# A change to a kernel

A Trainium2 kernel in Tile for eight cores. Each change is traced through the code before it is run; then its result is given, and at the end why.

## The kernel

This version passes the check below. Parts that the changes do not touch are left out, as marked.

~~~python
import math
from contextlib import ExitStack
import ml_dtypes
import numpy as np
import concourse.bass as bass
from concourse import mybir
BF = mybir.dt.bfloat16
F32 = mybir.dt.float32
U32 = mybir.dt.uint32
I32 = mybir.dt.int32
A = mybir.AluOpType
AF = mybir.ActivationFunctionType
AX = mybir.AxisListType
# ... lines 14 to 25 left out
def kernel(tc, ins, outs):
    nc = tc.nc
    out = outs[0]
    V, S, G, T, SP = nc.vector, nc.scalar, nc.gpsimd, nc.tensor, nc.sync
# ... lines 30 to 38 left out
    tie_r = np.stack([np.ones(2048), np.ones(2048), -(ids // 64) * 64 * eps, -(ids % 64) * eps])
    tie_l = np.zeros((8, 4, 256))
    for r in range(8):
        own = np.concatenate([ids[128 * r : 128 * r + 128], ids[1024 + 128 * r : 1152 + 128 * r]])
        tie_l[r] = np.stack([(own // 64) * 64 * eps, (own % 64) * eps, np.ones(256), np.ones(256)])
# ... lines 44 to 47 left out
    sb = es.enter_context(tc.sbuf_pool(name="sb", bufs=1))
    wk = es.enter_context(tc.sbuf_pool(name="wk", bufs=2))
    ps = es.enter_context(tc.psum_pool(name="ps", bufs=1))
    def t_(shape, dt, name):
        return sb.tile(shape, dt, name=name)
    def big(shape, dt=F32):
        return ps.tile(shape, dt, name="big", bufs=2)
    def sm(shape, dt=F32):
        return ps.tile(shape, dt, name="sm", bufs=4)
    pid = SP.partition_id()
    X = t_([128, 3, 128], BF, "X")
    V.memset(X[:, 2, :], 0.0)
# ... lines 60 to 64 left out
    for i in range(2):
        SP.dma_start(out=X[:, i, :], in_=xd[0, bass.ds(pid * 128 + 1024 * i, 128), :])
    SP.dma_start(out=X[0:1, 2, :], in_=xd[0, bass.ds((pid * 128 + 2047) % 2048, 1), :])
    SP.dma_start(out=X[1:2, 2, :], in_=xd[0, bass.ds(pid * 128 + 1023, 1), :])
# ... lines 69 to 71 left out
    G.dma_start(out=cols[:, 4:5], in_=ins["L0_attn_time_mix"][0, 0, :].rearrange("(p o) -> p o", o=1))
    G.dma_start(out=cols[:, 2:3], in_=ins["L0_attn_time_decay"][:, :])
    S.dma_start(out=WA[:, 0, :], in_=ins["L0_attn_Wk"][:, :])
    S.dma_start(out=WA[:, 1, :], in_=ins["L0_attn_Wv"][:, :])
    G.dma_start(out=WA[:, 2, :], in_=ins["L0_attn_Wr"][:, :])
    G.dma_start(out=WA[:, 3, :], in_=ins["L0_attn_Wo"][:, :])
    G.dma_start(out=cols[:, 3:4], in_=ins["L0_attn_time_first"][:, :])
# ... lines 79 to 82 left out
    V.memset(B1[:].bitcast(U32), 0)
# ... lines 84 to 102 left out
    SP.dma_start(out=wmod[:, 1, :], in_=ins["L1_wmod"][:, :])
    WQ = t_([16, 4, 128], BF, "WQ")
    for i, n in enumerate(("Wq", "Wk", "Wv")):
        SP.dma_start(out=WQ[:, i, :], in_=ins["L1_attn_" + n][:, :])
    SP.dma_start(out=WQ[0:8, 3, :], in_=ins["L1_ffn_router_w"][:, :])
    bqc = t_([128, 1], BF, "bqc")
    V.memset(bqc[:], 0.0)
    for g in range(4):
        SP.dma_start(
            out=bqc[32 * g : 32 * g + 8, :],
            in_=ins["L1_attn_bq"][8 * (g % 2) : 8 * (g % 2) + 8].rearrange("(p o) -> p o", o=1),
        )
    BV = t_([128, 16], BF, "BV")
    V.memset(BV[:], 0.0)
    SP.dma_start(out=BV[0:1, :], in_=ins["L1_attn_bv"][:].rearrange("(o e) -> o e", o=1))
    ones = t_([128, 256], BF, "ones")
    V.memset(ones[:], 1.0)
    ident = t_([128, 128], BF, "ident")
    G.affine_select(
        out=ident[:], in_=ones[:, 0:128], pattern=[[1, 128]], base=0, channel_multiplier=-1,
        compare_op=A.is_equal, fill=0.0,
    )
    jrow = t_([128, 128], F32, "jrow")
    G.iota(jrow[:], pattern=[[1, 128]], base=1, channel_multiplier=0, allow_small_or_imprecise_dtypes=True)
    ebase = t_([128, 2, 8], F32, "ebase")
# ... lines 128 to 133 stand in the diff
    scb = t_([128, 2, 128], BF, "scb")
    modT = t_([128, 12], F32, "modT")
    gaB = t_([128, 4, 128], F32, "gaB")
    gs = t_([128, 4, 128], F32, "gs")
    addc = t_([128, 6], F32, "addc")
    V.memset(addc[:], 0.0)
    V.memset(addc[:, 1:5:3], 1.0)
    def modulation(l):
        c_, o_ = cols[:, l : l + 1], sc_f[:, l : l + 1]
        if l == 0:
            S.activation(th[:], cols[:, 0:2], AF.Tanh, scale=0.5)
        V.scalar_tensor_tensor(out=sc[:, l : l + 1], in0=th[:, l : l + 1], scalar=1.0, in1=c_, op0=A.add, op1=A.mult)
        V.scalar_tensor_tensor(out=o_, in0=th[:, l : l + 1], scalar=1.0, in1=c_, op0=A.add, op1=A.mult)
        pm = sm([128, 6])
        for i in range(6):
            T.matmul(pm[:, i : i + 1], lhsT=wmod[:, l, i * 128 : (i + 1) * 128], rhs=sc[:, l : l + 1], start=True, stop=True)
        V.scalar_tensor_tensor(out=modT[:, 6 * l : 6 * l + 6], in0=pm[:], scalar=0.5, in1=addc[:], op0=A.mult, op1=A.add)
    def gates_pe(l):
        V.tensor_scalar(out=scb[:, l, :], in0=ones[:, 0:128], scalar1=sc_f[:, l : l + 1], scalar2=None, op0=A.mult)
        pg = sm([128, 2, 128])
        for i in range(2):
            T.matmul(pg[:, i, :], lhsT=scb[:, l, :], rhs=wmod[:, l, 256 + 384 * i : 384 + 384 * i], start=True, stop=True)
        return pg
    def gates(l, pg, i):
        v_, g_, o_ = pg[:, i, :], gs[:, 2 * l + i, :], gaB[:, 2 * l + i, :]
        V.tensor_scalar(out=g_, in0=v_, scalar1=0.0, scalar2=2.0, op0=A.is_ge, op1=A.mult)
        V.tensor_scalar(out=g_, in0=g_, scalar1=-1.0, scalar2=None, op0=A.add)
        V.scalar_tensor_tensor(out=o_, in0=v_, scalar=0.5, in1=g_, op0=A.mult, op1=A.mult)
        V.scalar_tensor_tensor(out=o_, in0=o_, scalar=0.25, in1=g_, op0=A.max, op1=A.mult)
# ... lines 163 to 173 left out
    def ln_stats(xt, n, act=False):
# ... lines 175 to 180 left out
        V.tensor_scalar(out=rs[:, 0:n], in0=mv[:, 0:n, 1], scalar1=1e-5, scalar2=None, op0=A.add)
# ... lines 182 to 184 left out
        else:
            G.tensor_tensor(out=rs[:, 0:n], in0=rs[:, 0:n], in1=nhalf[:, 0:n], op=A.pow)
# ... lines 187 to 191 left out
    def ln_T(xt, ci, si, out):
        xh = ln_stats(xt, 1)
        pt = sm([128, 128], BF)
        T.transpose(pt[:], xh[:, 0, :], ident[:])
        V.tensor_scalar(out=out, in0=pt[:], scalar1=modT[:, ci : ci + 1], scalar2=modT[:, si : si + 1],
                        op0=A.mult, op1=A.add)
    def warm(n):
        pd = big([128, 512])
        for _ in range(n):
# ... lines 201 to 207 left out
    pg0 = gates_pe(0)
# ... lines 209 to 212 left out
    def part(i0, i1, p):
        for i in range(i0, i1):
            V.bn_stats(out=st[0:p, i, :], in_=X[0:p, i, :])
            V.bn_aggr(out=mv[0:p, i, :], in_=st[0:p, i, :])
        V.tensor_scalar(out=rs[0:p, i0:i1], in0=mv[0:p, i0:i1, 1], scalar1=1e-5, scalar2=None, op0=A.add)
        S.activation(rs[0:p, i0:i1], rs[0:p, i0:i1], AF.Ln)
        S.activation(rs[0:p, i0:i1], rs[0:p, i0:i1], AF.Exp, scale=-0.5)
    def norm(i0, i1, p):
        for i in range(i0, i1):
            V.tensor_scalar(out=xh[0:p, i, :], in0=X[0:p, i, :], scalar1=mv[0:p, i, 0:1], scalar2=rs[0:p, i : i + 1],
                            op0=A.subtract, op1=A.mult)
    part(0, 2, 128)
    V.tensor_copy(out=mixc[:, 0:1], in_=cols[:, 4:5])
    V.tensor_scalar(out=mixc[:, 1:2], in0=cols[:, 4:5], scalar1=-1.0, scalar2=1.0, op0=A.mult, op1=A.add)
    part(2, 3, 2)
    S.activation(ntd[:], cols[:, 2:3], AF.Exp)
    V.tensor_scalar(out=ntd[:], in0=ntd[:], scalar1=-1.0, scalar2=None, op0=A.mult)
    pw = sm([128, 4, 128], BF)
    for i in range(4):
        T.transpose(pw[:, i, :], WA[:, i, :], ident[:])
# ... lines 233 to 239 left out
    pt = sm([128, 3, 128], BF)
    for i in range(2):
        T.transpose(pt[:, i, :], xh[:, i, :], ident[:])
    T.transpose(pt[:, 2, 0:2], xh[0:2, 2, :], ident[0:2, 0:2])
    hT = t_([128, 2, 129], BF, "hT0")
    V.tensor_scalar(out=hT[:, :, 1:129], in0=pt[:, 0:2, :], scalar1=modT[:, 1:2], scalar2=modT[:, 0:1],
                    op0=A.mult, op1=A.add)
    V.tensor_scalar(out=hT[:, :, 0], in0=pt[:, 2, 0:2], scalar1=modT[:, 1:2], scalar2=modT[:, 0:1],
                    op0=A.mult, op1=A.add)
    V.tensor_scalar(out=hT[:, 0, 0:1], in0=hT[:, 0, 0:1], scalar1=tab[:, 0:1], scalar2=None, op0=A.mult)
    kvr = []
    for i in range(3):
        p = sm([128, 2, 128])
        T.matmul(p[:], lhsT=WTm[:, 2 * i, :], rhs=hT[:, :, 1:129], start=True, stop=False)
        T.matmul(p[:], lhsT=WTm[:, 2 * i + 1, :], rhs=hT[:, :, 0:128], start=False, stop=True)
        kvr.append(p)
    warm(14)
    V.tensor_scalar(out=dcy[:, :, 1:129], in0=ones[:].rearrange("p (i f) -> p i f", i=2), scalar1=dec0[:, 1:2],
                    scalar2=None, op0=A.mult)
    gates(0, pg0, 0)
    kk = kkp[:, :, :, 1:129]
    S.activation(kk[:, 0], kvr[0][:], AF.Exp)
    V.tensor_scalar(out=kk[:, 0], in0=kk[:, 0], scalar1=E60, scalar2=None, op0=A.min)
    V.tensor_tensor(out=kk[:, 1], in0=kk[:, 0], in1=kvr[1][:], op=A.mult)
# ... lines 264 to 266 left out
        V.tensor_tensor_scan(out=inc[:, k].rearrange("p i f -> p (i f)"), data0=dcy[:].rearrange("p i f -> p (i f)"),
                             data1=kkp[:, k].rearrange("p i f -> p (i f)"), initial=0.0, op0=A.mult, op1=A.add)
    V.tensor_copy(out=esend[:], in_=inc[:, :, :, 128])
# ... lines 270 to 276 left out
    V.tensor_scalar(out=er[:], in0=er[:], scalar1=1e18, scalar2=1.0, op0=A.min, op1=A.add)
    loc = t_([128, 2, 2, 128], F32, "loc")
    for k in range(2):
        V.scalar_tensor_tensor(out=loc[:, k, :, :], in0=kk[:, k], scalar=uu[:, 0:1], in1=inc[:, k, :, 0:128],
                               op0=A.mult, op1=A.add)
    S.activation(er[:], er[:], AF.Ln)
    S.activation(er[:], er[:], AF.Exp, scale=-1.0)
    V.tensor_scalar(out=loc[:, 0, :, :], in0=loc[:, 0, :, :], scalar1=1e-9, scalar2=None, op0=A.add)
    decr = t_([128, 2, 128], F32, "decr")
    V.scalar_tensor_tensor(out=loc[:, 1, :, :], in0=loc[:, 1, :, :], scalar=1e-11, in1=er[:], op0=A.mult, op1=A.mult)
    V.scalar_tensor_tensor(out=decr[:], in0=dec0[:, 0:128].unsqueeze(1).to_broadcast([128, 2, 128]), scalar=1e-11,
                           in1=er[:], op0=A.mult, op1=A.mult)
    V.tensor_tensor(out=WoT[:], in0=pw[:, 3, :], in1=gaB[:, 0, :], op=A.mult)
    ev = t_([128, 2, 16], F32, "ev")
    V.tensor_copy(out=ev[:].rearrange("p k (i r) -> p k i r", i=2), in_=eall[:].rearrange("p r (k i) -> p k i r", k=2))
    cs = t_([128, 2, 16], F32, "cs")
    for k in range(2):
        V.tensor_tensor_scan(out=cs[:, k, :], data0=dec0[:, 128:129].to_broadcast([128, 16]), data1=ev[:, k, :],
                             initial=0.0, op0=A.mult, op1=A.add)
    cm = t_([128, 2, 2, 16], F32, "cm")
    V.tensor_tensor(out=cm[:], in0=cs[:].unsqueeze(2).to_broadcast([128, 2, 2, 16]),
                    in1=tab[:, 2:34].rearrange("p (i q) -> p i q", i=2).unsqueeze(1).to_broadcast([128, 2, 2, 16]), op=A.mult)
    car = t_([128, 2, 2], F32, "car")
    V.tensor_reduce(out=car[:], in_=cm[:], axis=AX.X, op=A.add)
# ... lines 301 to 303 left out
    po = sm([128, 2, 128])
    for i in range(2):
        V.scalar_tensor_tensor(out=den[:, i, :], in0=dec0[:, 0:128], scalar=car[:, 0, i : i + 1], in1=loc[:, 0, i, :],
                               op0=A.mult, op1=A.add)
# ... lines 308 to 310 left out
        V.scalar_tensor_tensor(out=num[:, i, :], in0=decr[:, i, :], scalar=car[:, 1, i : i + 1], in1=loc[:, 1, i, :],
                               op0=A.mult, op1=A.add)
    for i in range(2):
        V.tensor_tensor(out=rw[:, i, :], in0=num[:, i, :], in1=den[:, i, :], op=A.mult)
        T.matmul(po[:, i, :], lhsT=rw[:, i, :], rhs=WoT[:], start=True, stop=True)
    V.tensor_tensor(out=x1[:, 0, :], in0=po[:, 0, :], in1=X[:, 0, :], op=A.add)
    warm(14)
    x1_ins = V.tensor_tensor(out=x1[:, 1, :], in0=po[:, 1, :], in1=X[:, 1, :], op=A.add)
    WG = t_([128, 8, 512], BF, "WG")
    WU = t_([128, 8, 512], BF, "WU")
    WD = t_([128, 8, 4, 128], BF, "WD")
    V.tensor_copy(out=WG[:, 0, 0:1], in_=car[:, 0, 0:1])
    for a in range(0, 8, 4):
        SP.dma_start(out=WG[:, a : a + 4, :], in_=ins["L1_ffn_wg"][a : a + 4].rearrange("e d f -> d e f"))
        SP.dma_start(out=WU[:, a : a + 4, :], in_=ins["L1_ffn_wu"][a : a + 4].rearrange("e d f -> d e f"))
        SP.dma_start(
            out=WD[:, a : a + 4, :, :],
            in_=ins["L1_ffn_wd"][a : a + 4].rearrange("e (p c) d -> p e c d", c=4),
        )
    x2 = t_([128, 2, 128], F32, "x2")
    h2T = t_([128, 2, 128], BF, "h2T")
    xh = ln_stats(x1, 2, True)
    S.preload_act_table_set("gelu_and_others")
    pt = sm([128, 2, 128], BF)
    for t in range(2):
        T.transpose(pt[:, t, :], xh[:, t, :], ident[:])
    V.tensor_scalar(out=h2T[:], in0=pt[:], scalar1=modT[:, 4:5], scalar2=modT[:, 3:4], op0=A.mult, op1=A.add)
    acc = t_([128, 2, 128], F32, "acc")
# ... lines 339 to 374 stand in the diff
        py = sm([128, 128])
        for c in range(4):
            T.matmul(py[:], lhsT=gh[:, c, :], rhs=W2[:, e, c, :], start=(c == 0), stop=(c == 3))
        if e == 8:
            V.tensor_copy(out=acc[:, t, :], in_=py[:])
        else:
            V.scalar_tensor_tensor(out=acc[:, t, :], in0=py[:], scalar=gate[:, t, e : e + 1], in1=acc[:, t, :],
                                   op0=A.mult, op1=A.add)
    def l0_bias(t):
        pgt = sm([9, 128], BF)
        T.transpose(pgt[:], gateb[:, t, :], ident[:])
        gT = wk.tile([9, 128], BF, name="gT")
        V.tensor_copy(out=gT[:], in_=pgt[:])
        yield
        yield
        pb2 = sm([128, 128])
        T.matmul(pb2[:], lhsT=gT[:], rhs=B2[:], start=True, stop=True)
        V.tensor_tensor(out=acc[:, t, :], in0=pb2[:], in1=acc[:, t, :], op=A.add)
    HT = [t_([128, 8, 128], BF, f"HT{t}") for t in range(2)]
    h3T = t_([128, 2, 128], BF, "h3T")
    def l0_tail(t):
        V.tensor_tensor(out=acc[:, t, :], in0=acc[:, t, :], in1=gaB[:, 1, :], op=A.mult)
        V.tensor_tensor(out=x2[:, t, :], in0=acc[:, t, :], in1=x1[:, t, :], op=A.add)
        n = ln_part(x2[:, t, :])
        yield
        yield
        ln_norm(x2[:, t, :], n)
        yield
        pt = sm([128, 128], BF)
        T.transpose(pt[:], n[2][:], ident[:])
        V.tensor_scalar(out=h3T[:, t, :], in0=pt[:], scalar1=modT[:, 7:8], scalar2=modT[:, 6:7], op0=A.mult, op1=A.add)
        with tc.collective(replica_groups=ALL, shared_outs=[HT[t][:]], sems=1) as cc:
            n_inc = cc.remote_dma_broadcast_einops(HT[t][:], h3T[:, t, :], remote_sem=cc.sems[0], repeat="R p f -> S p R f")
            cc.wait_inc(cc.sems[0], n_inc, acquire=[HT[t][:]])
    def ln_part(x):
        st = wk.tile([128, 6], F32, name="lst")
        mv = wk.tile([128, 2], F32, name="lmv")
        rs = wk.tile([128, 1], F32, name="lrs")
        V.bn_stats(out=st[:], in_=x)
        V.bn_aggr(out=mv[:], in_=st[:])
        V.tensor_scalar(out=rs[:], in0=mv[:, 1:2], scalar1=1e-5, scalar2=None, op0=A.add)
        G.tensor_tensor(out=rs[:], in0=rs[:], in1=nhalf[:, 0:1], op=A.pow)
        return mv, rs, wk.tile([128, 128], BF, name="lxh")
    def ln_norm(x, n):
        V.tensor_scalar(out=n[2][:], in0=x, scalar1=n[0][:, 0:1], scalar2=n[1][:, 0:1], op0=A.subtract, op1=A.mult)
    def then(*gens):
        for g in gens:
            yield from g
    def step(side, n=1):
        for _ in range(n):
            next(side, None)
# ... lines 426 to 460 stand in the diff
        pg1 = gates_pe(1)
        yield
        gates(1, pg1, 0)
        yield
        gates(1, pg1, 1)
        V.tensor_scalar(out=gaBb[:], in0=gaB[:, 3, :], scalar1=1.0, scalar2=None, op0=A.mult)
        yield
        pq = sm([128, 4, 16], BF)
        for i in range(3):
            T.transpose(pq[:, i, :], WQ[:, i, :], ident[0:16, 0:16])
        T.transpose(pq[:, 3, 0:8], WQ[0:8, 3, :], ident[0:8, 0:8])
        for i in range(2):
            V.tensor_copy(
                out=stk[:, i, :].rearrange("p (a h x) -> p a h x", a=2, h=2)[:, :, :, 0:8],
                in_=pq[:, i, :].rearrange("p (h d) -> p h d", h=2).unsqueeze(1).to_broadcast([128, 2, 2, 8]),
            )
        V.tensor_copy(out=wvT[:], in_=pq[:, 2, :])
        V.tensor_copy(out=rwT[:], in_=pq[:, 3, 0:8])
        yield
        for g in range(4):
            V.tensor_scalar(out=kz[:, g : g + 1], in0=iop[:], scalar1=float(32 * g + 8), scalar2=None, op0=A.is_equal)
        V.tensor_reduce(out=kone[:], in_=kz[:], axis=AX.X, op=A.add)
        yield
        V.tensor_scalar(out=sel[:, 0:1], in0=iop[:], scalar1=7.5, scalar2=None, op0=A.is_lt)
        V.tensor_scalar(out=sel_f[:, 0:1], in0=iop[:], scalar1=31.5, scalar2=None, op0=A.is_gt)
# ... lines 486 to 491 stand in the diff
    NLB = 64
    Qs = t_([128, 2048], BF, "Qs")
    Qm = t_([128, 2048], BF, "Qm")
# ... lines 495 to 527 stand in the diff
            if g == 0:
                lb = sm([128, 128])
                T.matmul(lb[:], lhsT=Qs[rg : rg + 8, 0:128], rhs=Ks[rg : rg + 8, 0:128], start=True, stop=False)
                T.matmul(lb[:], lhsT=ident[:], rhs=tri[:], start=False, stop=True)
                V.tensor_reduce(out=LB[:, 0:1, h], in_=lb[:], axis=AX.X, op=A.max)
            j0 = 1 if g == 0 else 0
            lb = sm([128, 4, NLB])
            for j in range(j0, 4):
                i = 4 * g + j
                T.matmul(lb[:, j, :], lhsT=Qs[rg : rg + 8, 128 * i : 128 * i + 128],
                         rhs=Ks[rg : rg + 8, 0:NLB], start=True, stop=True)
            V.tensor_reduce(out=LB[:, 4 * g + j0 : 4 * g + 4, h], in_=lb[:, j0:4, :], axis=AX.X, op=A.max)
# ... lines 540 to 590 stand in the diff
        V.tensor_scalar(out=up[:, 0:n, :], in0=LB[:, 8 * t + j0 : 8 * t + 8, :], scalar1=WINDOW, scalar2=0.0,
# ... lines 592 to 611 stand in the diff
            nch = i // 4 + 1
# ... lines 613 to 619 stand in the diff
                             rhs=Ks[32 * h : 32 * h + 8, 512 * ch : 512 * ch + w], start=True, stop=not last)
                    if last:
                        T.matmul(s1[:, w - 128 : w], lhsT=ident[:], rhs=tri[:], start=False, stop=True)
                    V.tensor_reduce(out=pmx[:, h, ch : ch + 1], in_=s1[:, 0:w], axis=AX.X, op=A.max)
# ... lines 624 to 630 stand in the diff
        st_ = big([128, 2, 512])
        for h in range(2):
            rg = 32 * (2 * (j % 2) + h)
            T.matmul(st_[:, h, q0:512], lhsT=Ks[rg : rg + 9, 128 * j : 128 * j + 128],
                     rhs=Qm[rg : rg + 9, 512 * g + q0 : 512 * g + 512], start=True, stop=not diag)
# ... lines 636 to 642 stand in the diff
        for qt in range(max(0, j - 4 * g), 4):
            for h in range(2):
                T.matmul(po_[:, qt, h, :], lhsT=pT[:, h, 128 * qt : 128 * qt + 128], rhs=Vs[:, j, h, :],
                         start=(j == 0 and qt == 0 and h == 0), stop=(j == 4 * g + 3 and h == 1))
        if j == 4 * g + 3:
            rl = wk.tile([128, 4, 2, 1], F32, name="rl")
# ... lines 649 to 671 stand in the diff
                AT[t][:], att[:, 8 * t : 8 * t + 8, :], remote_sem=cc.sems[0], rearrange="R p S f -> S p R f")
            cc.wait_inc(cc.sems[0], n_inc, acquire=[AT[t][:]])
    x3 = t_([128, 2, 128], F32, "x3")
    h4T = t_([128, 2, 128], BF, "h4T")
# ... lines 676 to 683 stand in the diff
        n = ln_part(x3[:, t, :])
        yield
        yield
        ln_norm(x3[:, t, :], n)
        yield
        pt = sm([128, 128], BF)
        T.transpose(pt[:], n[2][:], ident[:])
        V.tensor_scalar(out=h4T[:, t, :], in0=pt[:], scalar1=modT[:, 10:11], scalar2=modT[:, 9:10], op0=A.mult, op1=A.add)
        yield
    def router(t):
        pl = sm([128, 8])
        T.matmul(pl[:], lhsT=h4T[:, t, :], rhs=rwT[:], start=True, stop=True)
        m4 = wk.tile([128, 8], F32, name="m4")
        ee = wk.tile([128, 8], F32, name="ee")
        s2 = wk.tile([128, 1], F32, name="s2")
        z4 = wk.tile([128, 1], F32, name="z4")
        wq = wk.tile([128, 2], F32, name="wq")
        rr = wk.tile([128, 2, 2], F32, name="rr")
        P3 = wk.tile([128, 2, 3], BF, name="P3")
        W3 = wk.tile([128, 2, 3, 8], BF, name="W3")
        V.max(out=m4[:], in_=pl[:])
        V.tensor_scalar(out=ee[:], in0=m4[:], scalar1=m4[:, 0:1], scalar2=None, op0=A.subtract)
        G.tensor_tensor(out=ee[:], in0=ebase[:, 0, :], in1=ee[:], op=A.pow)
        for s in range(2):
            V.tensor_scalar(out=oh[:, t, s, :], in0=pl[:], scalar1=m4[:, s : s + 1], scalar2=None, op0=A.is_equal)
        V.tensor_copy(out=ohb[:, t, :, 0:24].rearrange("p s (a b) -> p s a b", a=3),
                      in_=oh[:, t, :, :].unsqueeze(2).to_broadcast([128, 2, 3, 8]))
        yield
        yield
        V.tensor_reduce(out=z4[:], in_=ee[:], axis=AX.X, op=A.add)
        V.tensor_tensor(out=s2[:], in0=ee[:, 0:1], in1=ee[:, 1:2], op=A.add)
        V.scalar_tensor_tensor(out=s2[:], in0=z4[:], scalar=1e-6, in1=s2[:], op0=A.mult, op1=A.add)
        V.reciprocal(out=s2[:], in_=s2[:])
        V.tensor_scalar(out=ws[:, t, :], in0=ee[:, 0:2], scalar1=s2[:, 0:1], scalar2=None, op0=A.mult)
        V.tensor_scalar(out=wq[:], in0=ws[:, t, :], scalar1=1.0, scalar2=-1.0, op0=A.add, op1=A.add)
        V.tensor_copy(out=P3[:, :, 0], in_=wq[:])
        V.tensor_tensor(out=rr[:, 0, :], in0=wq[:], in1=P3[:, :, 0], op=A.subtract)
        V.tensor_copy(out=P3[:, :, 1], in_=rr[:, 0, :])
        V.tensor_tensor(out=P3[:, :, 2], in0=rr[:, 0, :], in1=P3[:, :, 1], op=A.subtract)
        V.tensor_tensor(out=W3[:], in0=oh[:, t, :, :].unsqueeze(2).to_broadcast([128, 2, 3, 8]),
                        in1=P3[:].unsqueeze(3).to_broadcast([128, 2, 3, 8]), op=A.mult)
        V.tensor_tensor(out=W3[:, 0], in0=W3[:, 0], in1=W3[:, 1], op=A.add)
        yield
        yield
        pwt = sm([24, 128], BF)
        T.transpose(pwt[:], W3[:, 0].rearrange("p a b -> p (a b)"), ident[:])
        wsnd = wk.tile([24, 128], BF, name="wsnd")
        V.tensor_copy(out=wsnd[:], in_=pwt[:])
        with tc.collective(replica_groups=ALL, shared_outs=[RW[t][0:24]], sems=1) as cc:
            n_inc = cc.remote_dma_broadcast_einops(RW[t][0:24], wsnd[:], remote_sem=cc.sems[0], repeat="R p f -> S p R f")
            cc.wait_inc(cc.sems[0], n_inc, acquire=[RW[t][0:24]])
        V.tensor_scalar(out=ohb[:, t, :, 32:35], in0=P3[:], scalar1=-1.0, scalar2=None, op0=A.mult)
        yield
        poh = sm([35, 2, 128], BF)
        for s in range(2):
            T.transpose(poh[:, s, :], ohb[:, t, s, 0:35], ident[:])
        V.tensor_copy(out=ohT[0:35, t, :, :], in_=poh[:])
        yield
    hh = t_([128, 8, 2, 4, 128], BF, "hh")
    def scale_wd():
        for e in range(8):
            V.tensor_tensor(out=WD[:, e], in0=WD[:, e], in1=gaBb[:].unsqueeze(1).to_broadcast([128, 4, 128]), op=A.mult)
            yield
    def l1_up(t, e):
        pg = sm([128, 4, 128])
        for c in range(4):
            T.matmul(pg[:, c, :], lhsT=WG[:, e, c::4], rhs=h4T[:, t, :], start=True, stop=True)
        sg = wk.tile([128, 4, 128], BF, name="sg", bufs=4)
        S.activation(sg[:], pg[:], AF.Silu)
        pu = sm([128, 4, 128])
# ... lines 754 to 757 left out
        else:
            ub = wk.tile([128, 4, 128], BF, name="ub16", bufs=4)
            S.activation(ub[:], pu[:], AF.Copy)
            V.tensor_tensor(out=hh[:, e, t, :, :], in0=ub[:], in1=sg[:], op=A.mult)
# ... lines 762 to 766 left out
    def rank(i, h):
        for s in range(2):
            for c in range(2):
                pr = sm([128, 512])
                T.matmul(pr[:], lhsT=ohT[:, i, s, :],
                         rhs=RW[h][:].rearrange("p r f -> p (r f)")[:, 512 * c : 512 * c + 512], start=True, stop=True)
                if h == 1 and c == 0:
                    jk = wk.tile([128, 512], BF, name="jka")
                    S.activation(jk[:], pr[:], AF.Sign, accum_out=cnt[:, i, s, 3:4])
                else:
                    k = c if h == 0 else 2
                    jk = wk.tile([128, 512], BF, name="jkv")
                    V.scalar_tensor_tensor(out=jk[:], in0=pr[:], scalar=0.0, in1=ones[:, 0:1].to_broadcast([128, 512]),
                                           op0=A.is_gt, op1=A.mult, accum_out=cnt[:, i, s, k : k + 1])
                yield
# ... lines 782 to 784 left out
    y = t_([128, 2, 128], BF, "y")
    YA = [t_([128, 8, 128], BF, f"YA{t}") for t in range(2)]
    ov = out[0, :, :].rearrange("(i r p) d -> p i r d", i=2, p=128)
    sl_ = t_([128, 2, 128], F32, "slots")
    def keep(t):
        V.tensor_reduce(out=c4[:, t], in_=cnt[:, t, :, 0:3], axis=AX.X, op=A.add)
        V.scalar_tensor_tensor(out=rk[:, t, :], in0=c4[:, t, :], scalar=2.0, in1=cnt[:, t, :, 3], op0=A.mult, op1=A.add)
        V.scalar_tensor_tensor(out=rk[:, t, :], in0=rk[:, t, :], scalar=127.5, in1=ws[:, t, :], op0=A.is_lt, op1=A.mult)
    def slots(t, yy):
        for s in range(2):
            for e in range(8):
                if e == 0:
                    V.tensor_scalar(out=sl_[:, s, :], in0=yy[:, e, :], scalar1=oh[:, t, s, e : e + 1], scalar2=None, op0=A.mult)
                else:
                    V.scalar_tensor_tensor(out=sl_[:, s, :], in0=yy[:, e, :], scalar=oh[:, t, s, e : e + 1], in1=sl_[:, s, :],
                                           op0=A.mult, op1=A.add)
                if e % 4 == 3:
                    yield
    def finish_half(t):
        with tc.collective(replica_groups=ALL, shared_outs=[YA[t][:]], sems=1) as cc:
            n_inc = cc.remote_dma_broadcast_einops(YA[t][:], y[:, t, :], remote_sem=cc.sems[0], repeat="R p f -> S p R f")
            cc.wait_inc(cc.sems[0], n_inc, acquire=[YA[t][:]])
        (SP, S)[t].dma_start(out=ov[:, t], in_=YA[t][:])
    for t in range(2):
# ... lines 809 to 853 stand in the diff
        if e > 3:
            l1_down(0, e - 4, yy0)
    en = enter_moe(1)
    for e in range(4, 8):
        step(en)
        l1_down(0, e, yy0)
    drain(en)
    rt = router(1)
    yy1 = big([128, 8, 128])
    for e in range(8):
        step(rt)
        l1_up(1, e)
        if e > 1:
            l1_down(1, e - 2, yy1)
    drain(rt)
    for e in range(6, 8):
        l1_down(1, e, yy1)
    drain(rank(1, 0))
    drain(slots(0, yy0))
    drain(rank(0, 1))
    drain(rank(1, 1))
    keep(0)
    V.scalar_tensor_tensor(out=ac[:, 0, :], in0=sl_[:, 0, :], scalar=rk[:, 0, 0:1], in1=x3[:, 0, :], op0=A.mult, op1=A.add)
    V.scalar_tensor_tensor(out=y[:, 0, :], in0=sl_[:, 1, :], scalar=rk[:, 0, 1:2], in1=ac[:, 0, :], op0=A.mult, op1=A.add)
    finish_half(0)
    keep(1)
    V.tensor_scalar(out=gw[:, 1, :], in0=oh[:, 1, 0, :], scalar1=rk[:, 1, 0:1], scalar2=None, op0=A.mult)
    V.scalar_tensor_tensor(out=gw[:, 1, :], in0=oh[:, 1, 1, :], scalar=rk[:, 1, 1:2], in1=gw[:, 1, :], op0=A.mult, op1=A.add)
    for e in range(8):
        V.scalar_tensor_tensor(out=(y if e == 7 else ac)[:, 1, :], in0=yy1[:, e, :], scalar=gw[:, 1, e : e + 1],
                               in1=(ac if e else x3)[:, 1, :], op0=A.mult, op1=A.add)
# ... lines 885 to 887 left out
~~~

## The check

Each version is built for the chip and then run in the instruction-level simulator with its race detector on. The run must end, and the outputs must be finite and agree with the reference within bounds. A version can fail by a data race, a semaphore race, a deadlock, NaN or inf, wrong values, a read of memory that it has not written, or a refusal by the build. The simulator fills memory that was never written with NaN and refuses most reads of bytes that still belong to an earlier tile. Tile gives a tile its slot at its first write; tiles of one tag take their slots in the order in which the code first writes them, while other ready work may be reordered; a deadlock over slots is found when the kernel is built. The race detector takes semaphore waits and drains, with what follows from them, as order. Queue order serves between TensorE's matmuls and transposes, except in the row-tile case below; on another engine it does not order a compute instruction's write after an earlier compute instruction's read, whatever the distance. It also counts as data races, when nothing orders them, two engines on one PSUM bank and 32-partition quadrant, reads included; two matmuls from different row tiles of one tiling mode into one bank and quadrant; and two Pool instructions in which different Q7 cores both read or both write the same 16 partitions, the cores being counted from each operand's start partition. A wait on an engine's compute instruction covers its earlier compute instructions. Most reads of SBUF or PSUM bytes last written under another tensor's name are refused, padding included.

## Change 1, to the kernel above

~~~diff
--- before.py
+++ after.py
@@ -128,6 +128,37 @@
     V.memset(ebase[:], math.e)
     nhalf = t_([128, 3], F32, "nhalf")
     V.memset(nhalf[:], -0.5)
+    ohb = t_([128, 2, 2, 39], BF, "ohb")
+    RW = [t_([39, 8, 128], BF, f"RW{t}") for t in range(2)]
+    gaBb = t_([128, 128], BF, "gaBb")
+    stk = t_([128, 2, 128], BF, "stk")
+    wvT = t_([128, 16], BF, "wvT")
+    rwT = t_([128, 8], BF, "rwT")
+    iop = t_([128, 1], F32, "iop")
+    kz = t_([128, 4], F32, "kz")
+    kone = t_([128, 1], F32, "kone")
+    sel = t_([128, 2], BF, "sel")
+    sel_f = t_([128, 2], F32, "sel_f")
+    selb = t_([128, 2, 128], BF, "selb")
+    zt = t_([128, 128], BF, "zt")
+    tri = t_([128, 128], BF, "tri")
+    triT = t_([128, 128], BF, "triT")
+    Mp = t_([128, 16, 128], BF, "Mp")
+    Vs = t_([128, 16, 2, 9], BF, "Vs")
+    bqc_f = t_([128, 1], F32, "bqc_f")
+    G.memset(stk[:], 0.0)
+    G.iota(iop[:], pattern=[[0, 1]], base=0, channel_multiplier=1, allow_small_or_imprecise_dtypes=True)
+    G.memset(zt[:], 0.0)
+    G.affine_select(out=tri[:], in_=zt[:], pattern=[[-1, 128]], base=0, channel_multiplier=1,
+                    compare_op=A.is_ge, fill=-1e30)
+    G.affine_select(out=triT[:], in_=zt[:], pattern=[[1, 128]], base=0, channel_multiplier=-1,
+                    compare_op=A.is_ge, fill=-1e30)
+    G.memset(Mp[:].bitcast(U32), 0)
+    G.memset(Vs[:, :, :, 8:9], 1.0)
+    G.memset(ohb[:], 0.0)
+    for t in range(2):
+        G.memset(RW[t][32:35, :, :], 1.0)
+        G.memset(RW[t][0:32, :, :], 0.0)
     sc_f = t_([128, 2], F32, "sc_f")
     th = t_([128, 2], F32, "th")
     sc = t_([128, 2], BF, "sc")
@@ -339,36 +370,33 @@
     gate = t_([128, 2, 9], F32, "gate")
     V.memset(gate[:, :, 8:9], 1.0)
     gateb = t_([128, 2, 9], BF, "gateb")
-    def l0_gate():
+    lg = t_([128, 2, 8], F32, "lg")
+    m8 = t_([128, 2, 8], F32, "m8")
+    msk = t_([128, 2, 8], F32, "msk")
+    zz = t_([128, 2], F32, "zz")
+    def l0_logits():
         pl = sm([128, 2, 8])
         for t in range(2):
             T.matmul(pl[:, t, :], lhsT=h2T[:, t, :], rhs=Wg[:], start=True, stop=False)
             T.matmul(pl[:, t, :], lhsT=ones[:, 0:128], rhs=BG[:], start=False, stop=True)
-        lg = wk.tile([128, 2, 8], F32, name="lg")
-        m8 = wk.tile([128, 2, 8], F32, name="m8")
-        msk = wk.tile([128, 2, 8], F32, name="msk")
-        zz = wk.tile([128, 2], F32, name="zz")
         V.tensor_copy(out=lg[:], in_=pl[:])
         for t in range(2):
             V.max(out=m8[:, t, :], in_=lg[:, t, :])
             V.tensor_scalar(out=msk[:, t, :], in0=lg[:, t, :], scalar1=m8[:, t, 1:2], scalar2=None, op0=A.is_ge)
             V.tensor_scalar(out=lg[:, t, :], in0=lg[:, t, :], scalar1=m8[:, t, 0:1], scalar2=None, op0=A.subtract)
             G.tensor_tensor(out=lg[:, t, :], in0=ebase[:, 0, :], in1=lg[:, t, :], op=A.pow)
-        yield
-        yield
-        for t in range(2):
-            V.tensor_reduce(out=zz[:, t : t + 1], in_=lg[:, t, :], axis=AX.X, op=A.add)
-            V.reciprocal(out=zz[:, t : t + 1], in_=zz[:, t : t + 1])
-            V.scalar_tensor_tensor(out=gate[:, t, 0:8], in0=lg[:, t, :], scalar=zz[:, t : t + 1], in1=msk[:, t, :],
-                                   op0=A.mult, op1=A.mult)
-        V.tensor_copy(out=gateb[:], in_=gate[:])
-        gates(0, pg0, 1)
+    def l0_gate(t):
+        V.tensor_reduce(out=zz[:, t : t + 1], in_=lg[:, t, :], axis=AX.X, op=A.add)
+        V.reciprocal(out=zz[:, t : t + 1], in_=zz[:, t : t + 1])
+        V.scalar_tensor_tensor(out=gate[:, t, 0:8], in0=lg[:, t, :], scalar=zz[:, t : t + 1], in1=msk[:, t, :],
+                               op0=A.mult, op1=A.mult)
+        V.tensor_copy(out=gateb[:, t, :], in_=gate[:, t, :])
     def l0_up(t, e):
-        ph = big([128, 4, 128])
+        ph = (sm if e % 3 == 2 else big)([128, 4, 128])
         for c in range(4):
             T.matmul(ph[:, c, :], lhsT=W1[:, e, c::4], rhs=h2T[:, t, :], start=True, stop=False)
             T.matmul(ph[:, c, :], lhsT=B1[:, e, c::4], rhs=ones[:, 0:128], start=False, stop=True)
-        gh = wk.tile([128, 4, 128], BF, name="gh", bufs=4)
+        gh = wk.tile([128, 4, 128], BF, name="gh", bufs=7)
         S.activation(gh[:], ph[:], AF.Gelu)
         return gh
     def l0_down(t, e, gh):
@@ -426,35 +454,6 @@
     def drain(side):
         for _ in side:
             pass
-    gaBb = t_([128, 128], BF, "gaBb")
-    stk = t_([128, 2, 128], BF, "stk")
-    wvT = t_([128, 16], BF, "wvT")
-    rwT = t_([128, 8], BF, "rwT")
-    iop = t_([128, 1], F32, "iop")
-    kz = t_([128, 4], F32, "kz")
-    kone = t_([128, 1], F32, "kone")
-    sel = t_([128, 2], BF, "sel")
-    sel_f = t_([128, 2], F32, "sel_f")
-    zt = t_([128, 128], BF, "zt")
-    tri = t_([128, 128], BF, "tri")
-    triT = t_([128, 128], BF, "triT")
-    Mp = t_([128, 16, 128], BF, "Mp")
-    Vs = t_([128, 16, 2, 9], BF, "Vs")
-    bqc_f = t_([128, 1], F32, "bqc_f")
-    def pool_consts():
-        G.memset(stk[:], 0.0)
-        G.iota(iop[:], pattern=[[0, 1]], base=0, channel_multiplier=1, allow_small_or_imprecise_dtypes=True)
-        G.memset(zt[:], 0.0)
-        G.affine_select(out=tri[:], in_=zt[:], pattern=[[-1, 128]], base=0, channel_multiplier=1,
-                        compare_op=A.is_ge, fill=-1e30)
-        G.affine_select(out=triT[:], in_=zt[:], pattern=[[1, 128]], base=0, channel_multiplier=-1,
-                        compare_op=A.is_ge, fill=-1e30)
-        G.memset(Mp[:].bitcast(U32), 0)
-        G.memset(Vs[:, :, :, 8:9], 1.0)
-        G.memset(ohb[:], 0.0)
-        for t in range(2):
-            G.memset(RW[t][32:35, :, :], 1.0)
-            G.memset(RW[t][0:32, :, :], 0.0)
     def prep():
         modulation(1)
         yield
@@ -486,6 +485,7 @@
         V.tensor_scalar(out=sel_f[:, 1:2], in0=iop[:], scalar1=39.5, scalar2=None, op0=A.is_lt)
         V.tensor_tensor(out=sel[:, 1:2], in0=sel_f[:, 0:1], in1=sel_f[:, 1:2], op=A.mult)
         V.tensor_copy(out=bqc_f[:], in_=bqc[:])
+        V.tensor_copy(out=selb[:], in_=sel[:].unsqueeze(2).to_broadcast([128, 2, 128]))
     RS8 = 1.0 / math.sqrt(8.0)
     SHIFT = 72.0 / RS8
     WINDOW = 148.0 / RS8
@@ -495,33 +495,33 @@
     Ks = t_([128, 2048], BF, "Ks")
     sqr = t_([128, 2, 1024], BF, "sqr")
     LB = t_([128, 16, 2], F32, "LB")
-    kmx = t_([128, 2, 2], F32, "kmx")
+    kmx = t_([128, 2, 4], F32, "kmx")
     att = t_([128, 16, 16], F32, "att")
     AT = [t_([128, 8, 16], F32, f"AT{t}") for t in range(2)]
     def put_m(src, i0, n):
         for h in range(2):
             V.tensor_copy(out=Mp[:, i0 : i0 + n, 8 + 32 * h :: 64],
                           in_=src[:, :, h : h + 1].to_broadcast([128, n, 2]))
-    def add_m(g):
-        pmt = sm([128, 512], BF)
+    def add_m(g, pmt=None):
+        if pmt is None:
+            pmt = sm([128, 512], BF)
         for j in range(4):
             T.transpose(pmt[:, 128 * j : 128 * j + 128], Mp[:, 4 * g + j, :], ident[:])
         sl = slice(512 * g, 512 * g + 512)
         V.tensor_tensor(out=Qm[:, sl], in0=pmt[:], in1=Qs[:, sl], op=A.add)
-    def kq(g, act):
-        src = HT[g // 2][:].rearrange("p r f -> p (r f)")[:, 512 * (g % 2) : 512 * (g % 2) + 512]
+    def proj(g, w):
+        pk_ = sm([128, 512])
+        T.matmul(pk_[:], lhsT=stk[:, w, :],
+                 rhs=HT[g // 2][:].rearrange("p r f -> p (r f)")[:, 512 * (g % 2) : 512 * (g % 2) + 512], start=True, stop=True)
+        return pk_
+    def put_k(g, pk_, act=False):
         sl = slice(512 * g, 512 * g + 512)
-        pk_ = sm([128, 512])
-        T.matmul(pk_[:], lhsT=stk[:, 1, :], rhs=src, start=True, stop=True)
         if act:
             S.activation(Ks[:, sl], pk_[:], AF.Identity, bias=kone[:, 0:1])
         else:
             V.tensor_scalar(out=Ks[:, sl], in0=pk_[:], scalar1=kone[:, 0:1], scalar2=None, op0=A.add)
-            yield
-        pq_ = sm([128, 512])
-        T.matmul(pq_[:], lhsT=stk[:, 0, :], rhs=src, start=True, stop=True)
-        V.tensor_scalar(out=Qs[:, sl], in0=pq_[:], scalar1=bqc_f[:, 0:1], scalar2=None, op0=A.add)
-        yield
+    def put_q(g, pq_):
+        V.tensor_scalar(out=Qs[:, 512 * g : 512 * g + 512], in0=pq_[:], scalar1=bqc_f[:, 0:1], scalar2=None, op0=A.add)
     def shift(g):
         for h in range(2):
             rg = 32 * h
@@ -540,51 +540,34 @@
         nm = wk.tile([128, 4, 2], F32, name="nm")
         V.tensor_scalar(out=nm[:], in0=LB[:, 4 * g : 4 * g + 4, :], scalar1=-1.0, scalar2=-SHIFT, op0=A.mult, op1=A.add)
         put_m(nm, 4 * g, 4)
-        yield
-        yield
-        add_m(g)
-        yield
     def values(t):
         pv_ = sm([128, 8, 16])
         for j in range(8):
             T.matmul(pv_[:, j, :], lhsT=HT[t][:, j, :], rhs=wvT[:], start=True, stop=False)
             T.matmul(pv_[:, j, :], lhsT=ones[:, 0:128], rhs=BV[:], start=False, stop=True)
         V.tensor_copy(out=Vs[:, 8 * t : 8 * t + 8, :, 0:8], in_=pv_[:].rearrange("p j (h d) -> p j h d", h=2))
-        yield
     fl = [t_([1, 1], I32, f"fl{t}") for t in range(2)]
-    def check(t):
-        sl = slice(1024 * t, 1024 * t + 1024)
-        V.tensor_tensor(out=sqr[:, 0, :], in0=Ks[:, sl], in1=Ks[:, sl], op=A.mult)
-        yield
-        V.tensor_tensor(out=sqr[:, 1, :], in0=Qs[:, sl], in1=Qs[:, sl], op=A.mult)
-        yield
-        yield
-        pn = sm([128, 2, 8, 2])
-        for w in range(2):
-            for j in range(8):
-                T.matmul(pn[:, w, j, :], lhsT=sqr[:, w, 128 * j : 128 * j + 128], rhs=sel[:], start=True, stop=True)
-        km = wk.tile([128, 2], BF, name="km")
-        qn = wk.tile([128, 8, 2], F32, name="qn")
-        V.tensor_reduce(out=kmx[:, t, :], in_=pn[:, 0, :, :].rearrange("p j h -> p h j"), axis=AX.X, op=A.max)
-        if t == 1:
-            V.tensor_tensor(out=kmx[:, 1, :], in0=kmx[:, 0, :], in1=kmx[:, 1, :], op=A.max)
-        V.tensor_scalar(out=km[:], in0=kmx[:, t, :], scalar1=1.03, scalar2=None, op0=A.mult)
-        V.tensor_copy(out=qn[:], in_=pn[:, 1])
-        yield
-        yield
-        pkm = sm([2, 128], BF)
-        T.transpose(pkm[:], km[:], ident[:])
-        kr = wk.tile([2, 1], F32, name="kr")
-        V.tensor_reduce(out=kr[:], in_=pkm[:], axis=AX.X, op=A.max)
-        dg = wk.tile([2, 2], BF, name="dg")
-        V.tensor_scalar(out=dg[:], in0=ident[0:2, 0:2], scalar1=kr[:, 0:1], scalar2=None, op0=A.mult)
-        yield
-        yield
-        pkb = sm([128, 2])
-        T.matmul(pkb[:], lhsT=ones[0:2, 0:128], rhs=dg[:], start=True, stop=True)
+    qn = t_([128, 2, 8, 2], F32, "qn")
+    def squares(g):
+        sl = slice(512 * g, 512 * g + 512)
+        o = slice(512 * (g % 2), 512 * (g % 2) + 512)
+        V.tensor_tensor(out=sqr[:, 0, o], in0=Ks[:, sl], in1=Ks[:, sl], op=A.mult)
+        V.tensor_tensor(out=sqr[:, 1, o], in0=Qs[:, sl], in1=Qs[:, sl], op=A.mult)
+    def k_norms(t, gg):
+        for h in range(2):
+            kn = sm([128, 512])
+            T.matmul(kn[:], lhsT=selb[:, h, :], rhs=sqr[:, 0, 512 * gg : 512 * gg + 512], start=True, stop=True)
+            V.tensor_reduce(out=kmx[:, h, 2 * t + gg : 2 * t + gg + 1], in_=kn[:], axis=AX.X, op=A.max)
+    def q_norms(t):
+        pn = sm([128, 8, 2])
+        for j in range(8):
+            T.matmul(pn[:, j, :], lhsT=sqr[:, 1, 128 * j : 128 * j + 128], rhs=sel[:], start=True, stop=True)
+        V.tensor_copy(out=qn[:, t], in_=pn[:])
+    bsb = [t_([128, 1], BF, f"bsb{t}") for t in range(2)]
+    def compare(t):
         kb = wk.tile([128, 2], F32, name="kb")
-        V.tensor_copy(out=kb[:], in_=pkb[:])
-        yield
+        V.tensor_reduce(out=kb[:], in_=kmx[:, :, 0 : 2 * t + 2], axis=AX.X, op=A.max)
+        V.tensor_scalar(out=kb[:], in0=kb[:], scalar1=1.03, scalar2=None, op0=A.mult)
         j0 = 1 - t
         n = 8 - j0
         up = wk.tile([128, 8, 2], F32, name="up")
@@ -592,20 +575,17 @@
                         op0=A.add, op1=A.max)
         V.tensor_tensor(out=up[:, 0:n, :], in0=up[:, 0:n, :], in1=up[:, 0:n, :], op=A.mult)
         ub = wk.tile([128, 8, 2], F32, name="ub")
-        V.tensor_tensor(out=ub[:, 0:n, :], in0=qn[:, j0:8, :], in1=kb[:].unsqueeze(1).to_broadcast([128, n, 2]), op=A.mult)
+        V.tensor_tensor(out=ub[:, 0:n, :], in0=qn[:, t, j0:8, :], in1=kb[:].unsqueeze(1).to_broadcast([128, n, 2]), op=A.mult)
         bad = wk.tile([128, 8, 2], F32, name="bad")
         V.tensor_tensor(out=bad[:, 0:n, :], in0=ub[:, 0:n, :], in1=up[:, 0:n, :], op=A.is_gt)
         bs = wk.tile([128, 1], F32, name="bs")
         V.tensor_reduce(out=bs[:], in_=bad[:, 0:n, :], axis=AX.XY, op=A.add)
-        bsb = wk.tile([128, 1], BF, name="bsb")
-        V.tensor_copy(out=bsb[:], in_=bs[:])
-        yield
-        yield
+        V.tensor_copy(out=bsb[t][:], in_=bs[:])
+    def flag(t):
         pbs = sm([1, 1])
-        T.matmul(pbs[:], lhsT=bsb[:], rhs=ones[:, 0:1], start=True, stop=True)
+        T.matmul(pbs[:], lhsT=bsb[t][:], rhs=ones[:, 0:1], start=True, stop=True)
         V.tensor_copy(out=fl[t][:], in_=pbs[:])
-        yield
-    def true_max(g):
+    def true_max(g, s1):
         tm = wk.tile([128, 4, 2], F32, name="tm")
         for j in range(4):
             i = 4 * g + j
@@ -613,7 +593,6 @@
             pmx = wk.tile([128, 2, 4], F32, name="pmx")
             for h in range(2):
                 for ch in range(nch):
-                    s1 = sm([128, 512])
                     w = min(512, 128 * (i + 1) - 512 * ch)
                     last = ch == nch - 1
                     T.matmul(s1[:, 0:w], lhsT=Qs[32 * h : 32 * h + 8, 128 * i : 128 * i + 128],
@@ -624,7 +603,7 @@
             V.tensor_reduce(out=tm[:, j, :], in_=pmx[:, :, 0:nch], axis=AX.X, op=A.max)
         V.tensor_scalar(out=tm[:], in0=tm[:], scalar1=-1.0, scalar2=None, op0=A.mult)
         put_m(tm, 4 * g, 4)
-        add_m(g)
+        add_m(g, s1[:, 0:256].bitcast(BF))
     def scores(g, j):
         q0 = max(0, j - 4 * g) * 128
         diag = j >= 4 * g
@@ -636,7 +615,7 @@
         if diag:
             for h in range(2):
                 T.matmul(st_[:, h, q0 : q0 + 128], lhsT=ident[:], rhs=triT[:], start=False, stop=True)
-        pT = wk.tile([128, 2, 512], BF, name="pT", bufs=4)
+        pT = wk.tile([128, 2, 512], BF, name="pT", bufs=7)
         S.activation(pT[:, :, q0:512], st_[:, :, q0:512], AF.Exp, scale=RS8)
         return pT
     def weigh(g, j, pT, po_):
@@ -649,23 +628,25 @@
             V.reciprocal(out=rl[:], in_=po_[:, :, :, 8:9])
             V.tensor_tensor(out=att[:, 4 * g : 4 * g + 4, :].rearrange("p q (h d) -> p q h d", h=2),
                             in0=po_[:, :, :, 0:8], in1=rl[:].to_broadcast([128, 4, 2, 8]), op=A.mult)
-    def attend(groups):
+    def attend(groups, acc=None):
         pend = []
         for g in groups:
-            po_ = sm([128, 4, 2, 9])
+            po_ = acc if acc is not None else sm([128, 4, 2, 9])
             for j in range(4 * g + 4):
                 pend.append((g, j, scores(g, j), po_))
                 if len(pend) > 2:
                     weigh(*pend.pop(0))
-                yield
+                yield g, j
         for p in pend:
             weigh(*p)
     def redo(t):
         rv = nc.values_load(fl[t][0:1, 0:1], engines=[ET.PE, ET.DVE, ET.Activation], min_val=0, max_val=4096)
         with tc.If(rv > 0):
+            s1 = sm([128, 512])
+            po_ = sm([128, 4, 2, 9])
             for g in (2 * t, 2 * t + 1):
-                true_max(g)
-                drain(attend([g]))
+                true_max(g, s1)
+                drain(attend([g], po_))
     def exchange_att(t):
         with tc.collective(replica_groups=ALL, shared_outs=[AT[t][:]], sems=1) as cc:
             n_inc = cc.remote_dma_broadcast_einops(
@@ -676,8 +657,6 @@
     oh = t_([128, 2, 2, 8], F32, "oh")
     ws = t_([128, 2, 2], F32, "ws")
     ohT = t_([39, 2, 2, 128], BF, "ohT")
-    ohb = t_([128, 2, 2, 39], BF, "ohb")
-    RW = [t_([39, 8, 128], BF, f"RW{t}") for t in range(2)]
     def enter_moe(t):
         V.tensor_tensor(out=x3[:, t, :], in0=AT[t][:].rearrange("p r f -> p (r f)"), in1=gaB[:, 2, :], op=A.mult)
         V.tensor_tensor(out=x3[:, t, :], in0=x3[:, t, :], in1=x2[:, t, :], op=A.add)
@@ -809,45 +788,94 @@
         SP.dma_start(out=RW[t][35:39, :, :], in_=tie_r_d[:, 1024 * t : 1024 * t + 1024].rearrange("p (r f) -> p r f", r=8))
     SP.dma_start(out=ohT[35:39, :, 0, :], in_=tie_l_d[bass.ds(pid * 4, 4), :].rearrange("p (t f) -> p t f", t=2))
     SP.dma_start(out=ohT[35:39, :, 1, :], in_=tie_l_d[bass.ds(pid * 4, 4), :].rearrange("p (t f) -> p t f", t=2))
-    side = then(l0_gate(), l0_bias(0), prep())
-    prev = None
+    side = then(prep())
+    pend = []
     for n, (t, e) in enumerate([(t, e) for t in range(2) for e in (8, 0, 1, 2, 3, 4, 5, 6, 7)]):
-        gh = l0_up(t, e)
-        step(side, 1 if n < 3 else 2)
-        if prev:
-            l0_down(*prev)
-        prev = (t, e, gh)
-        if n == 0:
-            pool_consts()
+        pend.append((t, e, l0_up(t, e)))
+        if n == 1:
+            l0_logits()
+        if n == 4:
+            l0_gate(0)
+            gates(0, pg0, 1)
+        if n == 6:
+            l0_gate(1)
+        if 4 < n < 9:
+            step(side)
         if n == 9:
             drain(side)
-            side = then(l0_tail(0), l0_bias(1))
+        if n >= 4 or n == 2:
+            l0_down(*pend.pop(0))
+        if n > 4 and len(pend) > 2:
+            l0_down(*pend.pop(0))
+        if n == 8:
+            b0 = l0_bias(0)
+            step(b0)
+        if n == 10:
+            drain(b0)
+            side = l0_tail(0)
+        if n > 11:
             step(side)
-    l0_down(*prev)
+        if n == 14:
+            b1 = l0_bias(1)
+            step(b1)
+        if n == 16:
+            drain(b1)
+    for p in pend:
+        l0_down(*p)
     drain(side)
     tail1 = l0_tail(1)
     step(tail1)
-    drain(kq(0, True))
+    put_k(0, proj(0, 1), True)
+    put_q(0, proj(0, 0))
     step(tail1, 2)
-    sh = shift(0)
-    step(sh)
+    put_k(1, proj(1, 1), True)
+    pq1 = proj(1, 0)
     drain(tail1)
     S.preload_act_table_set("exp_and_others")
-    drain(values(0))
-    drain(sh)
-    def run(gen, side, per):
-        for _ in gen:
-            step(side, per)
-        drain(side)
-    run(attend([0]), then(kq(1, False), shift(1)), 2)
-    run(attend([1]), then(check(0), kq(2, False), shift(2), values(1)), 3)
-    redo(0)
-    exchange_att(0)
-    run(attend([2]), then(kq(3, False), shift(3), check(1)), 2)
-    run(attend([3]), then(enter_moe(0), router(0), scale_wd(), rank(0, 0)), 2)
+    shift(0)
+    put_q(1, pq1)
+    values(0)
+    add_m(0)
+    shift(1)
+    en0 = enter_moe(0)
+    rt0 = router(0)
+    wd = scale_wd()
+    plan = {
+        (0, 1): lambda: add_m(1),
+        (1, 0): lambda: squares(0),
+        (1, 1): lambda: squares(1),
+        (1, 2): lambda: (k_norms(0, 0), put_k(2, proj(2, 1))),
+        (1, 3): lambda: (put_q(2, proj(2, 0)), k_norms(0, 1)),
+        (1, 4): lambda: q_norms(0),
+        (1, 5): lambda: shift(2),
+        (1, 6): lambda: (values(1), compare(0)),
+        (1, 7): lambda: add_m(2),
+        (2, 1): lambda: flag(0),
+        (2, 2): lambda: put_k(3, proj(3, 1)),
+        (2, 3): lambda: (redo(0), exchange_att(0)),
+        (2, 4): lambda: (put_q(3, proj(3, 0)), squares(2)),
+        (2, 6): lambda: shift(3),
+        (2, 7): lambda: (squares(3), k_norms(1, 0)),
+        (2, 8): lambda: add_m(3),
+        (2, 10): lambda: (k_norms(1, 1), q_norms(1)),
+        (3, 0): lambda: compare(1),
+        (3, 2): lambda: flag(1),
+        (3, 3): lambda: step(en0),
+        (3, 5): lambda: step(en0, 2),
+        (3, 7): lambda: step(en0),
+        (3, 8): lambda: step(rt0),
+        (3, 10): lambda: step(rt0, 2),
+        (3, 12): lambda: drain(rt0),
+    }
+    for at in attend([0, 1, 2, 3]):
+        plan.get(at, lambda: None)()
+        if at[0] == 2:
+            step(wd)
+    drain(rank(0, 0))
     redo(1)
     exchange_att(1)
     S.preload_act_table_set("silu_and_others")
+    drain(wd)
     yy0 = big([128, 8, 128])
     for e in range(8):
         l1_up(0, e)
~~~

### Trace

1. Hunks in the diff's order.
 a. Constants: `ohb`, `RW`, `gaBb`, `stk`, `Mp`, `Vs` and others are declared early, `selb` is new, and the Pool fills are issued there.
 b. L0: `l0_gate` is split into `l0_logits` and `l0_gate(t)`. `lg`, `m8`, `msk`, `zz` move to `sb`. `l0_up` takes `sm` for e%3==2. `gh` goes to 7 slots.
 c. The later declarations and `pool_consts` are removed. `prep` ends with a write of `selb`.
 d. `kq` becomes `proj`/`put_k`/`put_q`. `shift` and `values` lose their yields. `add_m` may take a PSUM operand.
 e. `check` becomes `squares`, `k_norms`, `q_norms`, `compare`, `flag`. `kmx` becomes [128,2,4]; `qn` and `bsb` become persistent.
 f. `true_max` takes one `s1`, `attend` takes `acc`, `redo` holds both. `pT` goes to 7 slots.
 g. The main L0 loop is rewritten, and attention is driven by `plan`.

2. Early fills. Does any name lose its initial write? `stk`, `iop`, `zt`, `tri`, `triT`, `Mp`, `Vs[..., 8:9]`, `ohb` and `RW[t][0:35]` are all filled, now before their readers in the code. `RW[t][35:39]` still comes by `SP.dma_start`. `tri` and `triT` read `zt` with all operands starting at partition 0, so each Q7 core reads what it wrote. `RW[t][32:35]` and `RW[t][0:32]` name disjoint partitions, so they share no byte. The remote write to `RW[t][0:24]` comes through a later collective. Closed.

3. The L0 pipeline, by hand. n=0: pend=[8]. n=1: [8,0], then logits. n=2: append 1, pop (0,8), which does the `tensor_copy` into `acc[:,0]`. n=3: [0,1,2]. n=4: append 3, `l0_gate(0)`, pop (0,0). n=5: append 4, pop 1 and, with length 3, pop 2, leaving [3,4]. n=6..17 pop one each: n=10 pops (0,7), n=11 pops (1,8), and two are left for the final loop. At most four `gh` are live against `bufs=7`.

4. Is `gate` written before its first reader? (0,0) is weighed at n=4 after `l0_gate(0)` in the same trip. (1,0) is weighed at n=12, after `l0_gate(1)` at n=6. `e == 8` needs no gate. `l0_bias(0)` starts at n=8 and ends at n=10, after the pop of (0,7) and before `l0_tail(0)` steps at n=12. `l0_bias(1)` drains at n=16, after the copy at n=11; the later adds into `acc[:,1]` commute. `l0_tail(0)` reads `gaB[:,1]` from `gates(0, pg0, 1)` at n=4. It reads `modT[:,6:8]` from `modulation(1)`, stepped at n=5. Closed.

5. `sm` slots in L0. `pg0` holds one of four until n=4. `ph` for e=8, e=2 and e=5 ends at its Gelu. `pl` ends at its copy, and each `py` at its accumulation. `pg1` is held over two yields of `prep` from n=6, after `pg0` ended. In code order three live slots are never exceeded. `ph` is [128,4,128] F32 = 2048 bytes, one bank, so it fits `sm`. In each 128-column slice the W1 matmul with start is followed directly by the B1 matmul, so a later start cannot harm a finished slice.

6. Attention start. `put_k(0)`, `put_q(0)`, `put_k(1)` and `pq1` come before `drain(tail1)`. `pq1` is held over `pt` and the `lb` tiles of `shift(0)`; those are transient, so two or three slots suffice. `put_q(1, pq1)` precedes `shift(1)`. `stk`, `kone`, `bqc_f` and `selb` are written in `prep`, drained at n=9. `shift` as printed has no yield left, nor has `values`, so the plain calls do execute.

7. Does each score find its operands? The plan runs after `scores(g,j)`.
 - Group 0: `add_m(0)` before the loop.
 - Group 1: `add_m(1)` at (0,1), with `put_m` from `shift(1)` earlier.
 - Group 2: `put_k(2)` (1,2), `put_q(2)` (1,3), `shift(2)` (1,5), `add_m(2)` (1,7).
 - Group 3: (2,2), (2,4), (2,6), (2,8).
 `Vs` blocks 8..15 come from `values(1)` at (1,6), before any weigh of group 2. Closed.

8. `sqr` reuse. `squares(0)` and `squares(1)` fill both halves at (1,0) and (1,1). `k_norms(0,0)` and `(0,1)` read at (1,2) and (1,3), and `q_norms(0)` at (1,4). `squares(2)` overwrites at (2,4), later than all of these. `k_norms(1,0)` at (2,7) and `(1,1)` with `q_norms(1)` at (2,10) follow `squares(2)` and `squares(3)`. `compare(0)` reads `kmx[:, :, 0:2]`, both written; `compare(1)` reads all four, also written.

9. Is the new key bound the same quantity? The Trainium skill's TensorE page gives lhsT.T @ rhs, so `selb[:, h, :]` puts the norm of every key on all 128 partitions. The reduce over 512 columns is the maximum of one group, and `compare` takes the maximum over groups 0..2t+1. The 1.03 factor is kept. Output is 512 fp32, one bank. Operands are BF SBUF tiles; the reduce reads PSUM on VectorE. The old transpose and `dg` spread are no longer needed.

10. `s1` reused across h. The two `Qs[32 * h : ...]` matmuls use row tiles 0 and 32 and now write one bank. Is that a collision? The PSUM page of the Trainium skill says different row tiles into one bank × quadrant collide when simultaneous. Between them stands `V.tensor_reduce(... in_=s1[:, 0:w] ...)`: it waits for the first matmul, and the next one overwrites what it reads and waits for it. For the last chunk the reduce also covers the `tri` matmul. The order is through semaphores, not the queue. Closed.

11. `s1[:, 0:256].bitcast(BF)`: 1024 bytes = 512 BF columns, filled by four transposes of 128, unit step and even runs, so each element lands at its own address. The same tensor name is kept. They follow the last reduce, and `V.tensor_tensor` reads them before group g+1 writes `s1` again. VectorE reading BF from PSUM is permitted. The other input, `Qs`, is in SBUF.

12. `redo(0)` inside the loop at (2,3). (1,7) was weighed at trip (2,1), so `att` of groups 0 and 1 is complete before `redo` may rewrite it, and `exchange_att(0)` follows. Live outside are `po_` of group 2 (one `sm`) and the `pT` of (2,2) and (2,3). Inside, `s1` and `po_` make three of four `sm`. At most three inner `pT` make five of seven; slots come from a free pool, so the outer two can stay. `st_` ends at its Exp. No wait cycle appears. Group 2's open accumulation is in its own bank, so the start of the inner `po_` clears no bits of it. The inner `po_` is read into `rl` and `att` before the second group starts at j=0.

13. Across groups in `attend`, is the next `po_` first written too soon? pend is FIFO: (1,0) is weighed after (0,3), so two accumulators do not overlap.

14. `flag(0)` at (2,1) writes `fl[0]` before `values_load` at (2,3). `flag(1)` at (3,2) precedes `redo(1)`. The collective order stays HT0, HT1, AT0, RW0, AT1. `enter_moe(0)` takes 1+2+1 steps, so `h4T` exists by (3,7), and `router(0)` starts at (3,8). `rank(0,0)` follows the drain of `rt0`. `scale_wd` gets 12 steps in group 2 for 8 experts, after `gaBb`, before `l1_down`.

15. Space. `pT` adds 3×2048 and `gh` 3×1024 bytes, `selb` 512; about 9.5 KiB net. The total cannot be formed, as declarations are left out. The large printed tiles (`hh` 16 KiB, WG/WU/WD 24, `pT` 14, Q/K tiles 12) leave room by rough count.

16. Weighing. No fault was found. The riskiest new access is the shared `s1` bank with two row tiles, closed by the `V.tensor_reduce` between the matmuls. Next is the conditional block amid an open accumulation, closed by the count of three `sm` slots. The forecast is a pass, with residual doubt over slot handling at the conditional block and the unseen space total.

Verdict before the run: it passes the check (chance of passing: 75 in 100).

### Result

The version deadlocked.

~~~text
concourse.bass_interp.DeadlockException: Deadlock detected!
Tile pT_1317 (needed by I-1268, BassTileConditionalBlock from kernel.py::644) is waiting for a slot of tag 'pT' (without tag= or offset=, a tile's tag is its name) of pool 'wk' (bufs=7); only 2 of that tag's slots are held (by pT_1229, pT_1246), but this control-flow block can't start until as many are free as its body uses.
If the tiles on a line above must be live at the same time, raise bufs= for their tag or give some of them another tag.
Core 0, ins I-1525, InstRemoteDMABroadcastHostgenTriggerAnt from kernel.py::652 deadlocked waiting for instruction I-1522, InstTensorTensor from kernel.py::629 to complete in instruction I-1525
Core 0, ins I-1525, InstRemoteDMABroadcastHostgenTriggerAnt from kernel.py::652 deadlocked waiting for instruction I-1362, InstTensorTensor from kernel.py::629 to complete in instruction I-1525
Core 0, ins I-1526, InstRemoteWaitInc from kernel.py::654 deadlocked waiting for instruction I-1525, InstRemoteDMABroadcastHostgenTriggerAnt from kernel.py::652 to complete in instruction I-1526
Core 0, ins I-1527, InstTensorTensor from kernel.py::724 deadlocked waiting for instruction I-1268, BassTileConditionalBlock from kernel.py::644 to start in instruction I-1527
Core 0, ins I-1529, InstMatmult from kernel.py::613 deadlocked waiting for instruction I-1502, InstMatmult from kernel.py::613 to start in instruction I-1529
Core 0, ins I-1529, InstMatmult from kernel.py::613 deadlocked waiting for instruction I-1268, BassTileConditionalBlock from kernel.py::644 to start in instruction I-1529
Core 0, ins I-1530, InstMatmult from kernel.py::613 deadlocked waiting for instruction I-1529, InstMatmult from kernel.py::613 to start in instruction I-1530
Core 0, ins I-1532, InstActivation from kernel.py::619 deadlocked waiting for instruction I-1529, InstMatmult from kernel.py::613 to complete in instruction I-1532
Core 0, ins I-1532, InstActivati
~~~

## Trying a fix

The message says that the conditional block I-1268 cannot start: tag pT has 7 slots, pT_1229 and pT_1246 hold 2, and as many must be free as the body uses. The body of redo(0) runs attend([0]) and attend([1]), so 4 + 8 = 12 pT tiles; that exceeds 7, so it likely counts as all 7, and 5 are free. The plan entry (2, 3) set this off: it puts redo(0) inside attend, where pend keeps the tiles of (2,2) and (2,3). Their weigh calls stand after the block. Step 12 counted three live inner tiles. A repair can make the body's need independent of held slots. Either a separate tag or 14 slots would do; the tag needs less space. The body's sm need, s1 and po_, already fits. The message's tail is cut.

~~~diff
--- before.py
+++ after.py
@@ -605,5 +605,5 @@
         put_m(tm, 4 * g, 4)
         add_m(g, s1[:, 0:256].bitcast(BF))
-    def scores(g, j):
+    def scores(g, j, again=False):
         q0 = max(0, j - 4 * g) * 128
         diag = j >= 4 * g
@@ -616,5 +616,5 @@
             for h in range(2):
                 T.matmul(st_[:, h, q0 : q0 + 128], lhsT=ident[:], rhs=triT[:], start=False, stop=True)
-        pT = wk.tile([128, 2, 512], BF, name="pT", bufs=7)
+        pT = wk.tile([128, 2, 512], BF, name="pTr" if again else "pT", bufs=3 if again else 7)
         S.activation(pT[:, :, q0:512], st_[:, :, q0:512], AF.Exp, scale=RS8)
         return pT
@@ -634,5 +634,5 @@
             po_ = acc if acc is not None else sm([128, 4, 2, 9])
             for j in range(4 * g + 4):
-                pend.append((g, j, scores(g, j), po_))
+                pend.append((g, j, scores(g, j, acc is not None), po_))
                 if len(pend) > 2:
                     weigh(*pend.pop(0))
~~~

The block no longer asks for a pT slot, and nothing outside it holds pTr. Three pTr slots match the at most three pending scores. For sm the body needs two of four while one is held; st_ in big ends at its Exp, and rl, tm and pmx are not held across the block. The new tag adds 6 KiB per partition, which should fit by rough count. A race hidden by the deadlock, or a space fault from the new tag, remains possible. Chance of passing: 77 in 100.

The patched version passed the check.

The pass confirms that the outer `pT` tiles kept the block from starting and that three `pTr` slots suffice for the body; 14 `pT` slots stay untested. The patched version was not run on a chip. The patch cures the fault for the check, keeps the seven outer slots and `redo(0)` at (2, 3), and gives up 6 KiB per partition. Weighing all of `pend` before `redo(0)` is another way, which was not run: it would leave no outer `pT` tile held over the block.

## Why change 1 failed

The rule that decides comes from the message: a conditional block starts only when as many slots of a tag are free as its whole body uses, since Tile schedules the block as one unit. Before the change, `run(attend([1]), ...)` exhausted its generator before `redo(0)`, so every `pT` tile had been weighed and none was held at the block.

On a chip. The build stops while the instructions are being ordered, so no program exists and nothing reaches a chip.

The trace in hindsight. Step 12 reached the right place and closed it wrongly: "At most three inner `pT` make five of seven; slots come from a free pool, so the outer two can stay." It counted the body's simultaneously live tiles as in straight-line code, and assumed without a check that a conditional block takes slots one by one while running. That an `If` is scheduled as a discrete unit should have prompted a count, for each tag, of the slots that the whole body may use. The count is of slots and not of tiles: the patched version passes with the same 12 tiles on the three slots of `pTr`.

The code also gave a hint: `redo` now hoists one `s1` and one `po_`, so its `sm` use is two, which fits beside the outer `po_` in four. `pT` got no such treatment. Step 16 named the conditional block as a doubt but rested on the `sm` count alone.

To carry over. When a change moves a `tc.If` block into a running pipeline, count for each tag the slots held at that point against what the whole body uses, not against what it holds live at once; a tag of the body's own avoids the conflict.
